# A change to a kernel

A Trainium2 kernel in raw Bass. Each change is traced through the code before it is run; then its result is given, and at the end why.

## The inputs

From the reference program:

~~~python
kernel_name = 'mk_flamingo_gated_d1_seqx_r2_133ca2'
~~~

The reference program's inputs, by name, type and shape:

~~~text
x: float32 [16, 512, 512]
ctx_1024: float32 [16, 512, 512]
mask_SxS2_bk0: bool [512, 512]
g_xattn: float32 [1]
g_ffn: float32 [1]
L0_xattn_Wq: float32 [512, 16, 32]
L0_xattn_Wk: float32 [512, 4, 32]
L0_xattn_Wv: float32 [512, 4, 32]
L0_xattn_Wo: float32 [128, 512]
L0_ffn_gate_w: float32 [512, 8]
L0_ffn_gate_b: float32 [8]
L0_ffn_w1: float32 [8, 512, 2048]
L0_ffn_b1: float32 [8, 2048]
L0_ffn_w2: float32 [8, 2048, 512]
L0_ffn_b2: float32 [8, 512]
~~~

## The kernel

This version passes the check below. Parts that the changes do not touch are left out, as marked.

~~~python
from contextlib import ExitStack
import numpy as np
import concourse.bass as bass
from concourse import mybir
ALU = mybir.AluOpType
ACT = mybir.ActivationFunctionType
AX = mybir.AxisListType
F32 = mybir.dt.float32
F32R = mybir.dt.float32r
I32 = mybir.dt.int32
U32 = mybir.dt.uint32
U8 = mybir.dt.uint8
P = 128
BATCHES, S, D = 16, 512, 512
TOKENS = BATCHES * S
NT = S // P
ND = D // P
QH, KVH, HD = 16, 4, 32
G = QH // KVH
PARTS = P // HD
UNITS = NT * KVH
E, TOP_K, FF = 8, 2, 2048
NF = FF // P
CAP = int(1.25 * TOKENS / E)
CT = CAP // P
ROWS = TOKENS + CAP
EPS = 1e-5
SCALE = float(HD) ** -0.5
MASKED = -3.0e38
FAR = 65536.0
def since(eng, sem, count, passed=None):
    if isinstance(count, int):
        if count > 0:
            eng.wait_ge(sem, count)
    else:
        eng.wait_ge(sem, count)
        if passed is not None:
            eng.sem_inc(passed, 1)
def product(nc, out, w_hi, w_lo, x_hi, x_lo, start, stop):
    nc.tensor.matmul(out, w_lo, x_hi, start=start, stop=False)
    nc.tensor.matmul(out, w_hi, x_lo, start=False, stop=False)
    return nc.tensor.matmul(out, w_hi, x_hi, start=False, stop=stop)
def attention_phase(nc, a):
    with ExitStack() as ctx:
        def sb(name, shape, dt=F32):
            return ctx.enter_context(nc.sbuf_tensor(name, shape, dt))
        def ps(name, shape):
            return ctx.enter_context(nc.psum_tensor(name, shape, F32))
        def sem(name):
            return ctx.enter_context(nc.semaphore(name))
# ... lines 51 to 57 left out
        unused = sb("unused", [P, E * CT, 2], I32)
# ... lines 59 to 86 left out
        row_sum = sb("row_sum", [P, UNITS])
        pT_sb = sb("pT_sb", [P, 2, S])
        inv_sum = sb("inv_sum", [P, KVH])
# ... lines 90 to 105 left out
        before = sb("before", [P, E])
        prior = sb("prior", [P, NT, E])
# ... lines 108 to 115 left out
        slot_i = sb("slot_i", [P, TOP_K, NT], I32)
        token_f = sb("token_f", [P, NT])
        info = sb("info", [P, TOP_K, NT, 2], I32)
        score_ps = ps("score_ps", [P, 2, S])
        pT_ps = ps("pT_ps", [P, 2, S])
        a_ps = ps("a_ps", [P, 2, S])
        y_ps = ps("y_ps", [P, S])
        o_bank = ps("o_bank", [P, S])
        o_ps, oT_ps, logit_ps = o_bank[:, 0:P], y_ps[:, 0:P], y_ps[:, 0:E]
        passed = sem("passed")
        kv_in = sem("kv_in")
        wq_in = sem("wq_in")
        rest_in = sem("rest_in")
        consts_set = sem("consts_set")
        tanh_set = sem("tanh_set")
        prepared = sem("prepared")
        prep_step = sem("prep_step")
        slots_cleared = sem("slots_cleared")
        padded = sem("padded")
        x_in = sem("x_in")
        ctx_in = sem("ctx_in")
        k_out = sem("k_out")
        q_out = sem("q_out")
        k_stacked = sem("k_stacked")
# ... lines 140 to 142 left out
        xn2_out = [sem(f"xn2_out{i}") for i in range(2)]
        routed = sem("routed")
        stats_set = sem("stats_set")
        aggr_set = sem("aggr_set")
# ... lines 147 to 153 left out
        exped = sem("exped")
        turned = sem("turned")
        pT_even = sem("pT_even")
        pT_odd = sem("pT_odd")
        weighed = sem("weighed")
        inv_set = sem("inv_set")
        o_set = sem("o_set")
# ... lines 161 to 173 left out
        gate_step = sem("gate_step")
# ... lines 175 to 179 left out
        A_STEPS = [("c", 0), ("c", 1), ("c", 2), ("c", 3), ("k", 0), ("v", 0),
                   ("x", 0), ("x", 1), ("x", 2), ("x", 3), ("q", 0)]
        NA = len(A_STEPS)
        LO_AT = {j: n for n, j in enumerate(j for j, (what, _) in enumerate(A_STEPS) if what != "v")}
        NLO = len(LO_AT)
        J_K, J_V, J_Q = 4, 5, 10
        LOADS = 6
        NCONST = 13
        PREPARE_AT = {J_K: "kv", J_Q - 3: "q", NA: "rest"}
        GD, GP = 11, 5
        RING = [("A", 0), ("A", 1), ("X", 1), ("A", 2), ("A", 3), ("A", 4), ("A", 5), ("X", 2), ("A", 6),
                ("A", 7), ("A", 8), ("A", 9), ("X", 3), ("A", 10), ("X", 0), ("R", 0)]
        assert len(RING) % 2 == 0
        def ring_bank(user):
            return a_ps[:, RING.index(user) % 2]
        def ring_free(eng, user, b):
            r = RING.index(user)
            while True:
                r -= 2
                what, k = RING[r % len(RING)]
# ... lines 200 to 212 left out
        k_parked, q_parked = (nc.dram_tensor(n, [2, P, S], F32, kind="Internal").ap() for n in ("k_parts", "q_parts"))
# ... lines 214 to 218 left out
        def bodies(emit, eng):
            emit(-1, 1, False, False, True)
            emit(0, 0, True, False, True)
            with eng.Fori(0, (BATCHES - 4) // 2) as i:
                emit(i * 2 + 1, 1, True, True, True)
                emit(i * 2 + 2, 0, True, True, True)
            emit(BATCHES - 3, 1, True, True, True)
            emit(BATCHES - 2, 0, True, True, True)
            emit(BATCHES - 1, 1, True, True, False)
            emit(BATCHES, 0, False, True, False)
        def due(slot, b, par, main, prev, n, first, every=1):
            for at, bb, pp, live in ((slot, b, par, main), (slot + UNITS, b - 1, 1 - par, prev)):
                k, rest = divmod(at - first, every)
                if live and rest == 0 and 0 <= k < n:
                    return k, bb, pp
            return None
        block = ctx.enter_context(nc.Block())
        @block.sync
        def _(sp):
# ... lines 238 to 246 left out
                     (g_raw[:, 0:1], a["g_xattn"].partition_broadcast(P)),
                     (g_raw[:, 1:2], a["g_ffn"].partition_broadcast(P))]
            assert len(loads) == LOADS
            for to, of in loads:
                sp.dma_start(to, of).then_inc(rest_in, 16)
            sp.wait_ge(consts_set, NCONST)
            sp.dma_start(a["slot_table"].rearrange("(n p) c -> p n c", p=P), unused[:]).then_inc(slots_cleared, 16)
            def emit(b, par, main, prev, nxt):
                n = b + 1
                for s in range(UNITS):
                    if isinstance(b, int) and b == 0 and s < (ROWS - TOKENS) // P:
                        sp.dma_start(out_t[TOKENS // P + s], zeros[:]).then_inc(padded, 16)
                        sp.dma_start(tab_t[TOKENS // P + s], zeros[:]).then_inc(padded, 16)
                    if s == 5 and nxt and not (isinstance(n, int) and n == BATCHES - 1):
                        since(sp, a_made, n * NA + 4, passed)
                        sp.dma_start(ctx_sb[:], c_v[n + 1]).then_inc(ctx_in, 16)
                    if s == 6 and nxt and not (isinstance(n, int) and n == BATCHES - 1):
                        since(sp, xn_set, n * NT + NT, passed)
                        sp.dma_start(x_sb[:], x_v[n + 1]).then_inc(x_in, 16)
                    if s == J_K + 1 and nxt:
                        park(n, k_parked, k_flat, J_K, k_out, k_stacked)
                    if s == J_K + 2 and nxt:
                        stack(n, k_stack[1 - par], k_parked, (0, 1, 0, 1), k_out, k_stacked)
                    if s == J_Q + 1 and nxt:
                        park(n, q_parked, q_flat, J_Q, q_out, q_stacked)
                    if s == J_Q + 2 and nxt:
                        stack(n, q_stack[1 - par], q_parked, (0, 0, 1, 1), q_out, q_stacked)
                    if it := due(s, b, par, main, prev, NT, 5, 4):
                        q, bb, _ = it
                        since(sp, x2_set, bb * NT + q - 1, passed)
                        sp.dma_start(x_again[:, q % 2], x_t[bb * NT + q]).then_inc(again_in[q % 2], 16)
                    if it := due(s, b, par, main, prev, NT, 11, 4):
                        q, bb, _ = it
                        since(sp, x2_set, bb * NT + q + 1, passed)
                        sp.dma_start(out_t[bb * NT + q], x2[:, q % 2]).then_inc(x2_out[q % 2], 16)
                    if it := due(s, b, par, main, prev, NT, 13, 4):
                        q, bb, _ = it
                        since(sp, xn2_set, bb * NT + q + 1, passed)
                        sp.dma_start(tab_t[bb * NT + q], xn2[:, q % 2]).then_inc(xn2_out[q % 2], 16)
            def park(n, to, of, j, out, stacked):
                since(sp, stacked, n * (PARTS * 16), passed)
                since(sp, a_hi, n * NA + j + 1, passed)
                since(sp, a_lo, n * NLO + LO_AT[j] + 1, passed)
                for part in range(2):
                    sp.dma_start(to[part], of[part][:].bitcast(F32)).then_inc(out, 16)
            def stack(n, to, of, parts, out, stacked):
                since(sp, out, (n + 1) * 32, passed)
                for g, part in enumerate(parts):
                    sp.dma_start(to[g * HD:(g + 1) * HD].bitcast(F32),
                                 of[part].rearrange("(h p) s -> p h s", p=HD)).then_inc(stacked, 16)
            bodies(emit, sp)
            sp.wait_ge(padded, 16 * 2 * ((ROWS - TOKENS) // P))
            for i in range(2):
                sp.wait_ge(x2_out[i], 16 * BATCHES * NT // 2)
                sp.wait_ge(xn2_out[i], 16 * BATCHES * NT // 2)
        @block.gpsimd
        def _(pool):
            nc.gpsimd.memset(ident[:], 0.0).then_inc(consts_set, 1)
            pool.wait_ge(consts_set, 1)
            nc.gpsimd.affine_select(out=ident[:], in_=ident[:], compare_op=ALU.not_equal, fill=1.0, base=0,
                                    pattern=[[-1, P]], channel_multiplier=1).then_inc(consts_set, 1)
            nc.gpsimd.memset(minus_half[:], -0.5).then_inc(consts_set, 1)
            nc.gpsimd.memset(unused[:], 0).then_inc(consts_set, 1)
            nc.gpsimd.memset(upto[:], 1.0).then_inc(consts_set, 1)
            nc.gpsimd.memset(zeros[:], 0.0).then_inc(consts_set, 1)
            nc.gpsimd.memset(ones[:], 1.0).then_inc(consts_set, 1)
            nc.gpsimd.memset(before[:], 0.0).then_inc(consts_set, 1)
            nc.gpsimd.iota(expert_no[:], [[1, E]], base=0, channel_multiplier=0,
                           allow_small_or_imprecise_dtypes=True).then_inc(consts_set, 1)
            nc.gpsimd.iota(slot_base[:], [[CAP, E]], base=-1, channel_multiplier=0,
                           allow_small_or_imprecise_dtypes=True).then_inc(consts_set, 1)
            nc.gpsimd.iota(token_f[:], [[P, NT]], base=0, channel_multiplier=1,
                           allow_small_or_imprecise_dtypes=True).then_inc(consts_set, 1)
            pool.wait_ge(consts_set, 11)
            nc.gpsimd.affine_select(out=upto[:], in_=upto[:], compare_op=ALU.is_ge, fill=0.0, base=0,
                                    pattern=[[1, P]], channel_multiplier=-1).then_inc(consts_set, 1)
            nc.gpsimd.iota(unused[:, :, 0].rearrange("p (e t) -> p e t", e=E), [[0, E], [P, CT]], base=TOKENS,
                           channel_multiplier=1).then_inc(consts_set, 1)
            def layernorm_scale(r, sh, mean, var, half, chain, done):
                nc.gpsimd.tensor_scalar(r, var, EPS, None, ALU.add).then_inc(chain, 1)
                nc.gpsimd.tensor_scalar(sh, mean, -1.0, None, ALU.mult).then_inc(chain, 1)
                since(pool, chain, done + 2, passed)
                nc.gpsimd.tensor_tensor(r, r, half, ALU.pow).then_inc(chain, 1)
                since(pool, chain, done + 3, passed)
                nc.gpsimd.tensor_tensor(sh, sh, r, ALU.mult).then_inc(chain, 1)
                since(pool, chain, done + 4, passed)
            def emit(b, par, main, prev, nxt):
                n = b + 1
                for s in range(UNITS):
# ... lines 336 to 355 left out
                    if it := due(s, b, par, main, prev, 1, 28):
# ... lines 357 to 363 left out
                        for t in range(NT):
                            nc.gpsimd.tensor_tensor(prior[:, t + 1] if t < NT - 1 else before[:], prior[:, t],
                                                    either[:, t], ALU.add)\
                                .then_inc(before_step, 1)
                            since(pool, before_step, bb * NT + t + 1, passed)
                    if it := due(s, b, par, main, prev, 1, 30):
                        _, bb, _ = it
                        since(pool, gate_step, (bb + 1) * GD + 6, passed)
                        for k in range(TOP_K):
                            nc.gpsimd.tensor_copy(info[:, k, :, 0], token_f[:]).then_inc(info_step, 1)
                        nc.gpsimd.tensor_scalar(info[:, 0, :, 1].bitcast(F32), share[:], g_tanh[:, 1:2], None,
                                                ALU.mult).then_inc(info_step, 1)
                        nc.gpsimd.tensor_tensor(ratio[:], ratio[:], share[:], ALU.mult).then_inc(gate_pool, 1)
                        since(pool, gate_pool, bb * GP + 4, passed)
                        nc.gpsimd.tensor_scalar(info[:, 1, :, 1].bitcast(F32), ratio[:], g_tanh[:, 1:2], None,
                                                ALU.mult).then_inc(info_step, 1)
                        since(pool, info_step, bb * 4 + 4, passed)
                        nc.gpsimd.tensor_scalar(token_f[:], token_f[:], float(S), None, ALU.add).then_inc(gate_pool, 1)
                    if it := due(s, b, par, main, prev, 1, 31):
                        _, bb, _ = it
                        since(pool, gate_step, (bb + 1) * GD + GD, passed)
                        if isinstance(bb, int) and bb == 0:
                            pool.wait_ge(slots_cleared, 16)
                        for k in range(TOP_K):
                            for t in range(NT):
                                nc.gpsimd.indirect_dma_start(
                                    out=a["slot_table"], out_offset=bass.IndirectOffsetOnAxis(
                                        ap=slot_i[:, k, t:t + 1], axis=0),
                                    in_=info[:, k, t, :], in_offset=None,
                                    bounds_check=E * CAP - 1, oob_is_err=False).then_inc(routed, 16)
                        since(pool, routed, (bb + 1) * (TOP_K * NT * 16), passed)
            bodies(emit, pool)
        @block.scalar
        def _(act):
            def emit(b, par, main, prev, nxt):
                n = b + 1
                for s in range(UNITS):
                    if it := due(s, b, par, main, prev, UNITS, 1):
                        u, bb, _ = it
                        act.wait_ge(masked, bb * UNITS + u + 1)
                        nc.scalar.activation(probs[:, u % 4], probs[:, u % 4], ACT.Exp, bias=row_min[:, u % 4],
                                             scale=-1.0, accum_out=row_sum[:, u:u + 1]).then_inc(exped, 1)
                    if isinstance(b, int) and b < 0 and s == NA:
                        act.wait_ge(rest_in, 16 * LOADS)
                        nc.scalar.activation(g_tanh[:], g_raw[:], ACT.Tanh).then_inc(tanh_set, 1)
                    if nxt and s < NA:
                        what, k = A_STEPS[s]
                        bank = ring_bank(("A", s))
                        act.wait_ge(a_made, n * NA + s + 1)
                        if what in "cx":
                            since(act, a_made, (n - 1) * NA + (J_V if what == "c" else J_Q) + 1)
                            to = (cT if what == "c" else xT)[0][:, k]
                        elif what == "v":
                            to = v_sb[1 - par][:].rearrange("p t e -> p (t e)")
                        else:
                            since(act, k_out if what == "k" else q_out, n * 32)
                            to = (k_flat if what == "k" else q_flat)[0][:]
                        nc.scalar.activation(to, bank, ACT.Copy).then_inc(a_hi, 1)
                    if it := due(s, b, par, main, prev, NT, 8, 4):
                        q, bb, _ = it
                        act.wait_ge(oT_made, bb * NT + q + 1)
                        since(act, y_made, bb * NT + q)
                        nc.scalar.activation(oT_hi[:], oT_ps, ACT.Copy).then_inc(oT_hi_set, 1)
                    if it := due(s, b, par, main, prev, NT, 13, 4):
                        q, bb, pp = it
                        act.wait_ge(xn2T_made, bb * NT + q + 1)
                        since(act, logits_made, bb * NT + q)
                        nc.scalar.activation(xn2T[:].rearrange("p c t -> p (c t)"), ring_bank(("X", q)), ACT.Copy)\
                            .then_inc(xn2T_set, 1)
                    if (it := due(s, b, par, main, prev, UNITS, 2)) and it[0] % 2 == 1:
                        u, bb, _ = it
                        act.wait_ge(turned, bb * UNITS + u + 1)
                        since(act, weighed, bb * UNITS + u - 1)
                        nc.scalar.activation(pT_sb[:, 1], pT_ps[:, 1], ACT.Copy).then_inc(pT_odd, 1)
                    if it := due(s, b, par, main, prev, 1, 29):
                        _, bb, _ = it
                        act.wait_ge(gate_pool, bb * GP + 3)
                        nc.scalar.activation(ratio[:], gap[:], ACT.Exp).then_inc(ratio_set, 1)
            bodies(emit, act)
        @block.vector
        def _(dve):
            prep = [0]
            def then(ins):
                prep[0] += 1
                ins.then_inc(prep_step, 1)
                dve.wait_ge(prep_step, prep[0])
            def split(*parts):
                for raw, hi, lo in parts:
                    last = nc.vector.tensor_copy(hi[:], raw[:])
                then(last)
                for raw, hi, lo in parts:
                    last = nc.vector.tensor_tensor(lo[:], raw[:], hi[:].bitcast(F32), ALU.subtract)
                return last
            def prepare(step):
# ... lines 458 to 468 left out
                else:
                    dve.wait_ge(tanh_set, 1)
                    dve.wait_ge(rest_in, 16 * LOADS)
                    then(nc.vector.tensor_scalar(wo_raw[:], wo_raw[:], g_tanh[:, 0:1], None, ALU.mult))
                    split((wo_raw, wo_hi, wo_lo)).then_inc(gate_step, GD)
                    nc.vector.tensor_scalar(mask_bias[:], mask_u8[:], 1.0, -MASKED, ALU.subtract, ALU.mult)\
                        .then_inc(prepared, 1)
                    dve.wait_ge(prepared, 3)
                    dve.wait_ge(consts_set, NCONST)
            def emit(b, par, main, prev, nxt):
                n = b + 1
                for s in range(UNITS):
                    if it := due(s, b, par, main, prev, NT, 7, 4):
                        q, bb, _ = it
                        m = bb * NT + q
                        dve.wait_ge(weighed, bb * UNITS + 4 * q + 4)
                        since(dve, oT_made, m)
                        nc.vector.reciprocal(inv_sum[:], row_sum[:, 4 * q:4 * q + 4]).then_inc(inv_set, 1)
                        dve.wait_ge(inv_set, m + 1)
                        nc.vector.tensor_tensor(
                            o_sb[:].rearrange("p (h e) -> p h e", h=KVH),
                            o_ps.rearrange("p (h e) -> p h e", h=KVH),
                            inv_sum[:].unsqueeze(2).to_broadcast([P, KVH, HD]), ALU.mult).then_inc(o_set, 1)
                    if it := due(s, b, par, main, prev, NT, 10, 4):
                        q, bb, _ = it
                        m = bb * NT + q
# ... lines 495 to 498 left out
                        nc.vector.tensor_tensor(x2[:, q % 2], y_ps[:], x_again[:, q % 2], ALU.add).then_inc(x2_set, 1)
                    if isinstance(b, int) and b < 0 and s in PREPARE_AT:
                        prepare(PREPARE_AT[s])
                    if main:
# ... lines 503 to 507 left out
                    if nxt and s in LO_AT:
                        what, k = A_STEPS[s]
                        hi, lo = {"c": cT, "x": xT, "k": k_flat, "q": q_flat}[what]
                        if what in "cx":
                            hi, lo = hi[:, k], lo[:, k]
                        else:
                            hi, lo = hi[:], lo[:]
                        dve.wait_ge(a_hi, n * NA + s + 1)
                        nc.vector.tensor_tensor(lo, ring_bank(("A", s)), hi.bitcast(F32), ALU.subtract)\
                            .then_inc(a_lo, 1)
                    if it := due(s, b, par, main, prev, NT, 8, 4):
                        q, bb, _ = it
                        dve.wait_ge(oT_hi_set, bb * NT + q + 1)
                        nc.vector.tensor_tensor(oT_lo[:], oT_ps, oT_hi[:].bitcast(F32), ALU.subtract)\
                            .then_inc(oT_lo_set, 1)
                    if nxt and 1 <= s <= NT:
                        since(dve, stats_set, n * NT + s, passed)
                        since(dve, ln_step, n * 4, passed)
                        nc.vector.bn_aggr(mean_var[:, s - 1], stats[:, s - 1]).then_inc(aggr_set, 1)
                    if it := due(s, b, par, main, prev, NT, 10, 4):
                        q, bb, _ = it
                        dve.wait_ge(x2_set, bb * NT + q + 1)
                        nc.vector.bn_stats(stats2[:], x2[:, q % 2]).then_inc(stats2_set, 1)
                    if (it := due(s, b, par, main, prev, UNITS, 2)) and it[0] % 2 == 0:
                        u, bb, _ = it
                        dve.wait_ge(turned, bb * UNITS + u + 1)
                        since(dve, weighed, bb * UNITS + u - 1)
                        nc.vector.tensor_copy(pT_sb[:, 0], pT_ps[:, 0]).then_inc(pT_even, 1)
                    if it := due(s, b, par, main, prev, NT, 15, 4):
                        q, bb, _ = it
                        dve.wait_ge(logits_made, bb * NT + q + 1)
                        nc.vector.tensor_tensor(logits[:, q], logit_ps, gate_b[:], ALU.add).then_inc(logits_set, 1)
                    if it := due(s, b, par, main, prev, NT, 10, 4):
                        q, bb, _ = it
                        m = bb * NT + q
# ... lines 543 to 548 left out
                    if it := due(s, b, par, main, prev, 1, 27):
# ... lines 550 to 559 left out
                        dve.wait_ge(gate_step, g + 2)
                        nc.vector.tensor_copy(best_f[:], best_no[:, :, 0:TOP_K]).then_inc(gate_step, 1)
                        dve.wait_ge(gate_step, g + 3)
                        for k in range(TOP_K):
# ... lines 564 to 567 left out
                    if it := due(s, b, par, main, prev, 1, 30):
                        _, bb, _ = it
                        g = (bb + 1) * GD
                        dve.wait_ge(ratio_set, bb + 1)
                        nc.vector.tensor_scalar(denom[:], ratio[:], 1.0, None, ALU.add).then_inc(gate_step, 1)
                        dve.wait_ge(gate_step, g + 5)
                        nc.vector.reciprocal(share[:], denom[:]).then_inc(gate_step, 1)
                    if it := due(s, b, par, main, prev, 1, 31):
                        _, bb, _ = it
# ... lines 577 to 585 left out
                        dve.wait_ge(gate_step, g + 8)
                        for k in range(TOP_K):
                            last = nc.vector.tensor_tensor(picked[:, k], chosen[:, k], slot_e[:], ALU.mult)
                        last.then_inc(gate_step, 1)
                        dve.wait_ge(gate_step, g + 9)
                        nc.vector.tensor_reduce(slot_f[:], picked[:], AX.X, ALU.add).then_inc(gate_step, 1)
                        dve.wait_ge(gate_step, g + 10)
                        nc.vector.tensor_copy(slot_i[:], slot_f[:]).then_inc(gate_step, 1)
            bodies(emit, dve)
        @block.tensor
        def _(pe):
            pe.wait_ge(consts_set, 2)
            def turn(to, of):
                return nc.tensor.transpose(to, of, ident[:])
            def prepare(n, par, j):
                what, k = A_STEPS[j]
# ... lines 602 to 611 left out
                else:
                    through = 4 if what in "kv" else 10
                    pe.wait_ge(a_hi, n * NA + through)
                    pe.wait_ge(a_lo, n * NLO + sum(i < through for i in LO_AT))
                    w_hi, w_lo = w_split[what]
# ... lines 617 to 628 left out
            def emit(b, par, main, prev, nxt):
                n = b + 1
                for s in range(UNITS):
                    if isinstance(b, int) and b < 0 and s < NA and A_STEPS[s][0] in "kq":
                        pe.wait_ge(prepared, 1 if A_STEPS[s][0] == "k" else 2)
                    if isinstance(b, int) and b == 0 and s == 0:
                        pe.wait_ge(prepared, 3)
                        pe.wait_ge(consts_set, NCONST)
                    if main:
                        q, h = divmod(s, KVH)
# ... lines 639 to 642 left out
                        nc.tensor.matmul(score_ps[:, s % 2], q_stack[par][:, h, q * P:(q + 1) * P], k_stack[par][:, h],
                                         start=True, stop=True).then_inc(scored, 1)
                    if nxt and s < NA:
                        prepare(n, 1 - par, s)
                    if it := due(s, b, par, main, prev, UNITS, 2):
                        u, bb, _ = it
                        pe.wait_ge(exped, bb * UNITS + u + 1)
                        since(pe, pT_odd if u % 2 else pT_even, bb * (UNITS // 2) + u // 2)
                        for t in range(NT):
                            last = turn(pT_ps[:, u % 2, t * P:(t + 1) * P], probs[:, u % 4, t * P:(t + 1) * P])
                        last.then_inc(turned, 1)
                    if it := due(s, b, par, main, prev, NT, 8, 4):
                        q, bb, _ = it
                        m = bb * NT + q
                        pe.wait_ge(o_set, m + 1)
                        since(pe, x2_set, m)
                        since(pe, logits_set, m - 1)
                        turn(oT_ps, o_sb[:]).then_inc(oT_made, 1)
                    if it := due(s, b, par, main, prev, NT, 9, 4):
                        q, bb, _ = it
                        m = bb * NT + q
                        pe.wait_ge(oT_hi_set, m + 1)
                        pe.wait_ge(oT_lo_set, m + 1)
                        product(nc, y_ps[:], oT_hi[:], oT_lo[:], wo_hi[:], wo_lo[:], True, True).then_inc(y_made, 1)
                    if it := due(s, b, par, main, prev, NT, 13, 4):
                        q, bb, pp = it
# ... lines 669 to 674 left out
                    if it := due(s, b, par, main, prev, NT, 15, 4):
# ... lines 676 to 678 left out
                        y_count = bb * NT + q + 2
                        pe.wait_ge(x2_set, min(y_count, BATCHES * NT) if isinstance(y_count, int) else y_count)
                        for c in range(ND):
                            last = nc.tensor.matmul(logit_ps, xn2T[:, c], gate_w[:, c],
# ... lines 683 to 692 left out
                    if it := due(s, b, par, main, prev, UNITS, 3):
                        u, bb, pp = it
                        q, h = divmod(u, KVH)
                        pe.wait_ge(pT_odd if u % 2 else pT_even, bb * (UNITS // 2) + u // 2 + 1)
                        if u == 0:
                            pe.wait_ge(a_hi, bb * NA + J_V + 1)
                        if h == 0:
                            since(pe, o_set, bb * NT + q)
# ... lines 701 to 706 left out
def expert_phase(nc, a):
    with ExitStack() as ctx:
        def sb(name, shape, dt=F32):
            return ctx.enter_context(nc.sbuf_tensor(name, shape, dt))
        def ps(name, shape):
            return ctx.enter_context(nc.psum_tensor(name, shape, F32))
        def sem(name):
            return ctx.enter_context(nc.semaphore(name))
        BLOCKS = [(0, 4), (4, 7), (7, 10)]
        NB = len(BLOCKS)
        STEPS = NB * NF
        WIDE = max(t1 - t0 for t0, t1 in BLOCKS)
# ... lines 719 to 722 left out
        x_rows = sb("x_rows", [P, 2, D])
# ... lines 724 to 728 left out
        y_sb = sb("y_sb", [P, WIDE, D])
# ... lines 730 to 732 left out
        take = sb("take", [P, CT, 2], I32)
# ... lines 734 to 736 left out
        t_ps = ps("t_ps", [P, 2, D])
        passed = sem("passed2")
# ... lines 739 to 742 left out
        b2_in = sem("b2_in")
        take_in = sem("take_in")
        give_in = sem("give_in")
        staged_in = [sem(f"staged_in{i}") for i in range(2)]
        w_hi_set = sem("w_hi_set")
        w_lo_set = sem("w_lo_set")
        gathered = [sem(f"gathered{i}") for i in range(2)]
        x_turned = sem("x_turned")
        xT_hi_set = sem("xT2_hi_set")
        xT_lo_set = sem("xT2_lo_set")
        h_made = sem("h_made")
        h_set = sem("h_set")
        h_lo_set = sem("h_lo_set")
        stepped = sem("stepped")
# ... lines 757 to 763 left out
        def block_of(t):
            return next(i for i, (t0, t1) in enumerate(BLOCKS) if t0 <= t < t1)
        TURNS = {4: (0, 7), 7: (0, 8), 10: (0, 9), 19: (1, 0), 22: (1, 1), 25: (1, 2), 28: (1, 3),
                 35: (1, 4), 38: (1, 5), 41: (1, 6)}
        EARLY = BLOCKS[0][1]
        AHEAD = 3
        def turn_at(g, e, first, last):
            if first and 1 <= g < 4:
                return e, EARLY + g - 1
            if g in TURNS:
                later, t = TURNS[g]
                if not (later and last):
                    return e + later, t
            return None
        def refills_at(g, e, first, last):
            if first and g + AHEAD < NF:
                return e, g + AHEAD
            if not first and g < 2:
                return e, NF - 2 + g
            if not last and g >= STEPS - NF + 2:
                return e + 1, g - (STEPS - NF + 2)
            return None
        def experts(emit, eng):
            emit(0, True, False)
            with eng.Fori(1, E - 1) as e:
                emit(e, False, False)
            emit(E - 1, False, True)
        def uses(i, e, blk):
            return e * sum(i < t1 - t0 for t0, t1 in BLOCKS) + sum(i < t1 - t0 for t0, t1 in BLOCKS[:blk])
        block = ctx.enter_context(nc.Block())
        @block.sync
        def _(sp):
            def stage(e, f):
                since(sp, w_lo_set, e * NF + f - 1, passed)
                sp.dma_start(staged[:, f % 2, 0:D].rearrange("p (c m) -> p c m", c=ND), w1_v[e, f])\
                    .then_inc(staged_in[f % 2], 16)
                sp.dma_start(staged[:, f % 2, D:2 * D], w2_v[e, f]).then_inc(staged_in[f % 2], 16)
            sp.dma_start(take[:], slots_v[0]).then_inc(take_in, 16)
            stage(0, 0)
            stage(0, 1)
            sp.dma_start(b1_rows[:], a["b1"].rearrange("e (f m) -> (e f) m", m=P)).then_inc(b1_in, 16)
            stage(0, 2)
            def emit(e, first, last):
                for g in range(STEPS):
                    if g == 3:
                        for i in range(WIDE):
                            since(sp, added[i], uses(i, e, 0) * 16, passed)
                        sp.dma_start(give[:], slots_v[e]).then_inc(give_in, 16)
                        since(sp, y_set, e * CT, passed)
                        sp.dma_start(b2[:], a["b2"][e].partition_broadcast(P)).then_inc(b2_in, 16)
                    if g == 6 and not last:
                        for i in range(2):
                            since(sp, gathered[i], (e + 1) * (CT // 2 * 16), passed)
                        sp.dma_start(take[:], slots_v[e + 1]).then_inc(take_in, 16)
                    if of := refills_at(g, e, first, last):
                        stage(*of)
            experts(emit, sp)
            for i in range(WIDE):
                sp.wait_ge(added[i], uses(i, E, 0) * 16)
        @block.gpsimd
        def _(pool):
            nc.gpsimd.memset(ident[:], 0.0).then_inc(ident_set, 1)
            pool.wait_ge(ident_set, 1)
            nc.gpsimd.affine_select(out=ident[:], in_=ident[:], compare_op=ALU.not_equal, fill=1.0, base=0,
                                    pattern=[[-1, P]], channel_multiplier=1).then_inc(ident_set, 1)
            def gather(e, t):
                since(pool, take_in, (e + 1) * 16, passed)
                since(pool, x_turned, e * CT + t - 1, passed)
                nc.gpsimd.indirect_dma_start(
                    out=x_rows[:, t % 2], out_offset=None, in_=a["xn2_table"],
                    in_offset=bass.IndirectOffsetOnAxis(ap=take[:, t, 0:1], axis=0)).then_inc(gathered[t % 2], 16)
            for t in range(EARLY + 2):
                gather(0, t)
            def emit(e, first, last):
                for g in range(STEPS):
                    if of := turn_at(g, e, first, last):
                        ee, t = of
                        if t + 2 < CT:
                            gather(ee, t + 2)
                        elif not last:
                            gather(ee + 1, t + 2 - CT)
                    if g % NF == 2 and (g > 2 or not first):
                        scatter_block(*((e, g // NF - 1) if g > 2 else (e - 1, NB - 1)))
            def scatter_block(e, blk):
                t0, t1 = BLOCKS[blk]
                since(pool, give_in, (e + 1) * 16, passed)
                if blk == 0:
                    for i in range(WIDE):
                        since(pool, added[i], uses(i, e, 0) * 16, passed)
                for i in range(t1 - t0):
                    since(pool, y_weighed, e * CT + t0 + i + 1, passed)
                    nc.gpsimd.indirect_dma_start(
                        out=a["out"], out_offset=bass.IndirectOffsetOnAxis(ap=give[:, t0 + i, 0:1], axis=0),
                        in_=y_sb[:, i], in_offset=None, compute_op=ALU.add).then_inc(added[i], 16)
            experts(emit, pool)
            scatter_block(E - 1, NB - 1)
        @block.scalar
        def _(act):
            act.wait_ge(b1_turned, 1)
            nc.scalar.activation(b1T[:], t_ps[:, 1, 0:P], ACT.Copy).then_inc(b1_set, 1)
            def x_high(e, t):
                act.wait_ge(x_turned, e * CT + t + 1)
                since(act, h_made, (e - 1) * STEPS + NF * (block_of(t) + 1))
                nc.scalar.activation(xT_hi[:, t].rearrange("p c t -> p (c t)"), t_ps[:, t % 2], ACT.Copy)\
                    .then_inc(xT_hi_set, 1)
            def w_high(e, f):
                act.wait_ge(staged_in[f % 2], (e * (NF // 2) + f // 2 + 1) * 32)
                since(act, stepped, (e - 1) * STEPS + (NB - 1) * NF + f + 1)
                nc.scalar.activation(w_hi[:, f], staged[:, f % 2], ACT.Copy).then_inc(w_hi_set, 1)
            def weigh_block(e, blk):
                t0, t1 = BLOCKS[blk]
                act.wait_ge(give_in, (e + 1) * 16)
                for i in range(t1 - t0):
                    act.wait_ge(y_set, e * CT + t0 + i + 1)
                    nc.scalar.activation(y_sb[:, i], y_sb[:, i], ACT.Copy,
                                         scale=give[:, t0 + i, 1:2].bitcast(F32)).then_inc(y_weighed, 1)
            for t in range(4):
                x_high(0, t)
            for f in range(AHEAD):
                w_high(0, f)
            def emit(e, first, last):
                for g in range(STEPS):
                    blk, f = divmod(g, NF)
                    n = (BLOCKS[blk][1] - BLOCKS[blk][0]) * P
                    since(act, h_made, e * STEPS + g + 1, passed)
                    since(act, stepped, e * STEPS + g - 1, passed)
                    bias = b1T[:, bass.ds(e * NF + f, 1)]
                    nc.scalar.activation(h[:, g % 2, 0:n], h_ps[:, g % 2, 0:n], ACT.Relu, bias=bias)
                    nc.scalar.activation(h_hi[:, g % 2, 0:n], h_ps[:, g % 2, 0:n], ACT.Relu, bias=bias)\
                        .then_inc(h_set, 1)
                    if of := turn_at(g, e, first, last):
                        x_high(*of)
                    if of := refills_at(g, e, first, last):
                        w_high(*of)
                    if f == 1 and (g > 1 or not first):
                        weigh_block(*((e, blk - 1) if blk else (e - 1, NB - 1)))
            experts(emit, act)
            weigh_block(E - 1, NB - 1)
        @block.vector
        def _(dve):
            def x_low(e, t):
                dve.wait_ge(xT_hi_set, e * CT + t + 1)
                nc.vector.tensor_tensor(xT_lo[:, t].rearrange("p c t -> p (c t)"), t_ps[:, t % 2],
                                        xT_hi[:, t].rearrange("p c t -> p (c t)").bitcast(F32), ALU.subtract)\
                    .then_inc(xT_lo_set, 1)
            def w_low(e, f):
                dve.wait_ge(w_hi_set, e * NF + f + 1)
                nc.vector.tensor_tensor(w_lo[:, f], staged[:, f % 2], w_hi[:, f].bitcast(F32), ALU.subtract)\
                    .then_inc(w_lo_set, 1)
            def bias_block(e, blk):
                t0, t1 = BLOCKS[blk]
                dve.wait_ge(b2_in, (e + 1) * 16)
                for i in range(t1 - t0):
                    if t0 + i < t1 - 1:
                        dve.wait_ge(y_made, e * (CT - NB) + t0 - blk + i + 1)
                    else:
                        dve.wait_ge(stepped, e * STEPS + (blk + 1) * NF)
                    since(dve, added[i], uses(i, e, blk) * 16)
                    nc.vector.tensor_tensor(y_sb[:, i], y_ps[:, i], b2[:], ALU.add).then_inc(y_set, 1)
            for t in range(4):
                x_low(0, t)
            for f in range(AHEAD):
                w_low(0, f)
            def emit(e, first, last):
                for g in range(STEPS):
                    blk, f = divmod(g, NF)
                    n = (BLOCKS[blk][1] - BLOCKS[blk][0]) * P
                    dve.wait_ge(h_set, e * STEPS + g + 1)
                    nc.vector.tensor_tensor(h_lo[:, g % 2, 0:n], h[:, g % 2, 0:n], h_hi[:, g % 2, 0:n].bitcast(F32),
                                            ALU.subtract).then_inc(h_lo_set, 1)
                    if of := turn_at(g, e, first, last):
                        x_low(*of)
                    if of := refills_at(g, e, first, last):
                        w_low(*of)
                    if f == 0 and (g > 0 or not first):
                        bias_block(*((e, blk - 1) if blk else (e - 1, NB - 1)))
            experts(emit, dve)
            bias_block(E - 1, NB - 1)
        @block.tensor
        def _(pe):
            pe.wait_ge(ident_set, 2)
            pe.wait_ge(b1_in, 16)
            nc.tensor.transpose(t_ps[:, 1, 0:P], b1_rows[:], ident[:]).then_inc(b1_turned, 1)
            pe.wait_ge(b1_set, 1)
            def turn(e, t):
                pe.wait_ge(gathered[t % 2], (e * (CT // 2) + t // 2 + 1) * 16)
                since(pe, xT_lo_set, e * CT + t - 1)
                for c in range(ND):
                    last = nc.tensor.transpose(t_ps[:, t % 2, c * P:(c + 1) * P], x_rows[:, t % 2, c * P:(c + 1) * P],
                                               ident[:])
                last.then_inc(x_turned, 1)
            def first_product(e, g):
                blk, f = divmod(g, NF)
                t0, t1 = BLOCKS[blk]
                if blk == 0:
                    pe.wait_ge(w_lo_set, e * NF + f + 1)
                if f == 0:
                    pe.wait_ge(xT_lo_set, e * CT + t1)
                since(pe, h_set, e * STEPS + g - 1)
                for c in range(ND):
                    w = slice(c * P, (c + 1) * P)
                    last = product(nc, h_ps[:, g % 2, 0:(t1 - t0) * P], w_hi[:, f, w], w_lo[:, f, w],
                                   xT_hi[:, t0:t1, c], xT_lo[:, t0:t1, c], c == 0, c == ND - 1)
                last.then_inc(h_made, 1)
            def second_product(e, g):
                blk, f = divmod(g, NF)
                t0, t1 = BLOCKS[blk]
                pe.wait_ge(h_lo_set, e * STEPS + g + 1)
                for i in range(t1 - t0):
                    if f == 0:
                        b0, b1 = BLOCKS[blk - 1]
                        since(pe, y_set, (e if blk else e - 1) * CT + min(b0 + i + 1, b1))
                    t = slice(i * P, (i + 1) * P)
                    last = product(nc, y_ps[:, i], h_hi[:, g % 2, t], h_lo[:, g % 2, t],
                                   w_hi[:, f, D:2 * D], w_lo[:, f, D:2 * D], f == 0, f == NF - 1)
                    if f == NF - 1 and i < t1 - t0 - 1:
                        last.then_inc(y_made, 1)
                last.then_inc(stepped, 1)
            for t in range(EARLY):
                turn(0, t)
            def emit(e, first, last):
                for g in range(STEPS):
                    first_product(e, g)
                    if of := turn_at(g, e, first, last):
                        turn(*of)
                    if g > 0:
                        second_product(e, g - 1)
                    elif not first:
                        second_product(e - 1, STEPS - 1)
            experts(emit, pe)
            second_product(E - 1, STEPS - 1)
TABLE_KIND = "Internal"
def build(nc, a):
    attention_phase(nc, a)
    expert_phase(nc, a)
_INS = {"x": "x", "ctx": "ctx_1024", "mask": "mask_SxS2_bk0", "g_xattn": "g_xattn", "g_ffn": "g_ffn",
# ... lines 1000 to 1002 left out
def kernel(**inputs):
# ... lines 1004 to 1007 left out
    for name, of in _INS.items():
        v = np.ascontiguousarray(inputs[of])
        arrays[f"in_{name}"] = v
        a[name] = nc.dram_tensor(f"in_{name}", v.shape, mybir.dt.from_np(v.dtype), kind="ExternalInput").ap()
    a["out"] = nc.dram_tensor("out_rows", [ROWS, D], F32, kind="ExternalOutput").ap()
    a["xn2_table"] = nc.dram_tensor("xn2_table", [ROWS, D], F32, kind=TABLE_KIND).ap()
    a["slot_table"] = nc.dram_tensor("slot_table", [E * CAP, 2], I32, kind=TABLE_KIND).ap()
# ... lines 1015 to 1018 left out
~~~

## The check

Each version is built for the chip and then run in the instruction-level simulator with its race detector on. The run must end, and the outputs must be finite and agree with the reference within bounds. A version can fail by a data race, a semaphore race, a deadlock, NaN or inf, wrong values, a read of memory that it has not written, or a refusal by the build. The simulator fills memory that was never written with NaN and refuses most reads of bytes that still belong to an earlier tile. The race detector takes semaphore waits and drains, with what follows from them, as order. Queue order serves between TensorE's matmuls and transposes, except in the row-tile case below; on another engine it does not order a compute instruction's write after an earlier compute instruction's read, whatever the distance. It also counts as data races, when nothing orders them, two engines on one PSUM bank and 32-partition quadrant, reads included; two matmuls from different row tiles of one tiling mode into one bank and quadrant; and two Pool instructions in which different Q7 cores both read or both write the same 16 partitions, the cores being counted from each operand's start partition. A wait on an engine's compute instruction covers its earlier compute instructions. Most reads of SBUF or PSUM bytes last written under another tensor's name are refused, padding included.

## Change 1, to the kernel above

~~~diff
--- before.py
+++ after.py
@@ -130,7 +130,6 @@
         tanh_set = sem("tanh_set")
         prepared = sem("prepared")
         prep_step = sem("prep_step")
-        slots_cleared = sem("slots_cleared")
         padded = sem("padded")
         x_in = sem("x_in")
         ctx_in = sem("ctx_in")
@@ -185,7 +184,7 @@
         J_K, J_V, J_Q = 4, 5, 10
         LOADS = 6
         NCONST = 13
-        PREPARE_AT = {J_K: "kv", J_Q - 3: "q", NA: "rest"}
+        PREPARE_AT = {1: "kv", J_K: "q", NA: "rest"}
         GD, GP = 11, 5
         RING = [("A", 0), ("A", 1), ("X", 1), ("A", 2), ("A", 3), ("A", 4), ("A", 5), ("X", 2), ("A", 6),
                 ("A", 7), ("A", 8), ("A", 9), ("X", 3), ("A", 10), ("X", 0), ("R", 0)]
@@ -250,7 +249,6 @@
             for to, of in loads:
                 sp.dma_start(to, of).then_inc(rest_in, 16)
             sp.wait_ge(consts_set, NCONST)
-            sp.dma_start(a["slot_table"].rearrange("(n p) c -> p n c", p=P), unused[:]).then_inc(slots_cleared, 16)
             def emit(b, par, main, prev, nxt):
                 n = b + 1
                 for s in range(UNITS):
@@ -322,6 +320,8 @@
                                     pattern=[[1, P]], channel_multiplier=-1).then_inc(consts_set, 1)
             nc.gpsimd.iota(unused[:, :, 0].rearrange("p (e t) -> p e t", e=E), [[0, E], [P, CT]], base=TOKENS,
                            channel_multiplier=1).then_inc(consts_set, 1)
+            pool.wait_ge(consts_set, NCONST)
+            nc.gpsimd.dma_start(a["slot_table"].rearrange("(n p) c -> p n c", p=P), unused[:]).then_inc(routed, 16)
             def layernorm_scale(r, sh, mean, var, half, chain, done):
                 nc.gpsimd.tensor_scalar(r, var, EPS, None, ALU.add).then_inc(chain, 1)
                 nc.gpsimd.tensor_scalar(sh, mean, -1.0, None, ALU.mult).then_inc(chain, 1)
@@ -369,6 +369,7 @@
                     if it := due(s, b, par, main, prev, 1, 30):
                         _, bb, _ = it
                         since(pool, gate_step, (bb + 1) * GD + 6, passed)
+                        since(pool, routed, 16 + bb * (TOP_K * NT * 16), passed)
                         for k in range(TOP_K):
                             nc.gpsimd.tensor_copy(info[:, k, :, 0], token_f[:]).then_inc(info_step, 1)
                         nc.gpsimd.tensor_scalar(info[:, 0, :, 1].bitcast(F32), share[:], g_tanh[:, 1:2], None,
@@ -383,7 +384,7 @@
                         _, bb, _ = it
                         since(pool, gate_step, (bb + 1) * GD + GD, passed)
                         if isinstance(bb, int) and bb == 0:
-                            pool.wait_ge(slots_cleared, 16)
+                            pool.wait_ge(routed, 16)
                         for k in range(TOP_K):
                             for t in range(NT):
                                 nc.gpsimd.indirect_dma_start(
@@ -391,8 +392,8 @@
                                         ap=slot_i[:, k, t:t + 1], axis=0),
                                     in_=info[:, k, t, :], in_offset=None,
                                     bounds_check=E * CAP - 1, oob_is_err=False).then_inc(routed, 16)
-                        since(pool, routed, (bb + 1) * (TOP_K * NT * 16), passed)
             bodies(emit, pool)
+            pool.wait_ge(routed, 16 + BATCHES * (TOP_K * NT * 16))
         @block.scalar
         def _(act):
             def emit(b, par, main, prev, nxt):
@@ -430,11 +431,11 @@
                         since(act, logits_made, bb * NT + q)
                         nc.scalar.activation(xn2T[:].rearrange("p c t -> p (c t)"), ring_bank(("X", q)), ACT.Copy)\
                             .then_inc(xn2T_set, 1)
-                    if (it := due(s, b, par, main, prev, UNITS, 2)) and it[0] % 2 == 1:
+                    if (it := due(s, b, par, main, prev, UNITS, 2)) and it[0] % 2 == 0:
                         u, bb, _ = it
                         act.wait_ge(turned, bb * UNITS + u + 1)
                         since(act, weighed, bb * UNITS + u - 1)
-                        nc.scalar.activation(pT_sb[:, 1], pT_ps[:, 1], ACT.Copy).then_inc(pT_odd, 1)
+                        nc.scalar.activation(pT_sb[:, 0], pT_ps[:, 0], ACT.Copy).then_inc(pT_even, 1)
                     if it := due(s, b, par, main, prev, 1, 29):
                         _, bb, _ = it
                         act.wait_ge(gate_pool, bb * GP + 3)
@@ -482,9 +483,8 @@
                         q, bb, _ = it
                         m = bb * NT + q
                         dve.wait_ge(weighed, bb * UNITS + 4 * q + 4)
+                        dve.wait_ge(inv_set, m + 1)
                         since(dve, oT_made, m)
-                        nc.vector.reciprocal(inv_sum[:], row_sum[:, 4 * q:4 * q + 4]).then_inc(inv_set, 1)
-                        dve.wait_ge(inv_set, m + 1)
                         nc.vector.tensor_tensor(
                             o_sb[:].rearrange("p (h e) -> p h e", h=KVH),
                             o_ps.rearrange("p (h e) -> p h e", h=KVH),
@@ -520,6 +520,11 @@
                         dve.wait_ge(oT_hi_set, bb * NT + q + 1)
                         nc.vector.tensor_tensor(oT_lo[:], oT_ps, oT_hi[:].bitcast(F32), ALU.subtract)\
                             .then_inc(oT_lo_set, 1)
+                    if it := due(s, b, par, main, prev, NT, 6, 4):
+                        q, bb, _ = it
+                        dve.wait_ge(exped, bb * UNITS + 4 * q + 4)
+                        since(dve, o_set, bb * NT + q)
+                        nc.vector.reciprocal(inv_sum[:], row_sum[:, 4 * q:4 * q + 4]).then_inc(inv_set, 1)
                     if nxt and 1 <= s <= NT:
                         since(dve, stats_set, n * NT + s, passed)
                         since(dve, ln_step, n * 4, passed)
@@ -528,11 +533,11 @@
                         q, bb, _ = it
                         dve.wait_ge(x2_set, bb * NT + q + 1)
                         nc.vector.bn_stats(stats2[:], x2[:, q % 2]).then_inc(stats2_set, 1)
-                    if (it := due(s, b, par, main, prev, UNITS, 2)) and it[0] % 2 == 0:
+                    if (it := due(s, b, par, main, prev, UNITS, 2)) and it[0] % 2 == 1:
                         u, bb, _ = it
                         dve.wait_ge(turned, bb * UNITS + u + 1)
                         since(dve, weighed, bb * UNITS + u - 1)
-                        nc.vector.tensor_copy(pT_sb[:, 0], pT_ps[:, 0]).then_inc(pT_even, 1)
+                        nc.vector.tensor_copy(pT_sb[:, 1], pT_ps[:, 1]).then_inc(pT_odd, 1)
                     if it := due(s, b, par, main, prev, NT, 15, 4):
                         q, bb, _ = it
                         dve.wait_ge(logits_made, bb * NT + q + 1)
@@ -590,6 +595,7 @@
                         dve.wait_ge(gate_step, g + 9)
                         nc.vector.tensor_reduce(slot_f[:], picked[:], AX.X, ALU.add).then_inc(gate_step, 1)
                         dve.wait_ge(gate_step, g + 10)
+                        since(dve, routed, 16 + bb * (TOP_K * NT * 16))
                         nc.vector.tensor_copy(slot_i[:], slot_f[:]).then_inc(gate_step, 1)
             bodies(emit, dve)
         @block.tensor
@@ -747,6 +753,7 @@
         w_hi_set = sem("w_hi_set")
         w_lo_set = sem("w_lo_set")
         gathered = [sem(f"gathered{i}") for i in range(2)]
+        first_in = sem("first_in")
         x_turned = sem("x_turned")
         xT_hi_set = sem("xT2_hi_set")
         xT_lo_set = sem("xT2_lo_set")
@@ -788,6 +795,8 @@
             with eng.Fori(1, E - 1) as e:
                 emit(e, False, False)
             emit(E - 1, False, True)
+        def gathers_to(e, t):
+            return e * (CT // 2) + t // 2 + 1 - EARLY // 2
         def uses(i, e, blk):
             return e * sum(i < t1 - t0 for t0, t1 in BLOCKS) + sum(i < t1 - t0 for t0, t1 in BLOCKS[:blk])
         block = ctx.enter_context(nc.Block())
@@ -813,7 +822,7 @@
                         sp.dma_start(b2[:], a["b2"][e].partition_broadcast(P)).then_inc(b2_in, 16)
                     if g == 6 and not last:
                         for i in range(2):
-                            since(sp, gathered[i], (e + 1) * (CT // 2 * 16), passed)
+                            since(sp, gathered[i], gathers_to(e, CT - 2 + i) * 16, passed)
                         sp.dma_start(take[:], slots_v[e + 1]).then_inc(take_in, 16)
                     if of := refills_at(g, e, first, last):
                         stage(*of)
@@ -832,7 +841,12 @@
                 nc.gpsimd.indirect_dma_start(
                     out=x_rows[:, t % 2], out_offset=None, in_=a["xn2_table"],
                     in_offset=bass.IndirectOffsetOnAxis(ap=take[:, t, 0:1], axis=0)).then_inc(gathered[t % 2], 16)
-            for t in range(EARLY + 2):
+            pool.wait_ge(take_in, 16)
+            for t in range(EARLY):
+                nc.gpsimd.indirect_dma_start(
+                    out=y_sb[:, t], out_offset=None, in_=a["xn2_table"],
+                    in_offset=bass.IndirectOffsetOnAxis(ap=take[:, t, 0:1], axis=0)).then_inc(first_in, 16)
+            for t in range(EARLY, EARLY + 2):
                 gather(0, t)
             def emit(e, first, last):
                 for g in range(STEPS):
@@ -945,11 +959,15 @@
             pe.wait_ge(b1_in, 16)
             nc.tensor.transpose(t_ps[:, 1, 0:P], b1_rows[:], ident[:]).then_inc(b1_turned, 1)
             pe.wait_ge(b1_set, 1)
-            def turn(e, t):
-                pe.wait_ge(gathered[t % 2], (e * (CT // 2) + t // 2 + 1) * 16)
+            def turn(e, t, early=False):
+                if early:
+                    pe.wait_ge(first_in, EARLY * 16)
+                else:
+                    pe.wait_ge(gathered[t % 2], gathers_to(e, t) * 16)
                 since(pe, xT_lo_set, e * CT + t - 1)
                 for c in range(ND):
-                    last = nc.tensor.transpose(t_ps[:, t % 2, c * P:(c + 1) * P], x_rows[:, t % 2, c * P:(c + 1) * P],
+                    last = nc.tensor.transpose(t_ps[:, t % 2, c * P:(c + 1) * P],
+                                               (y_sb[:, t] if early else x_rows[:, t % 2])[:, c * P:(c + 1) * P],
                                                ident[:])
                 last.then_inc(x_turned, 1)
             def first_product(e, g):
@@ -980,7 +998,7 @@
                         last.then_inc(y_made, 1)
                 last.then_inc(stepped, 1)
             for t in range(EARLY):
-                turn(0, t)
+                turn(0, t, early=True)
             def emit(e, first, last):
                 for g in range(STEPS):
                     first_product(e, g)
~~~

### Trace

1. The hunks, in order.
- `slots_cleared` goes.
- `PREPARE_AT` moves "kv" from s=4 to s=1 and "q" from s=7 to s=4.
- The `slot_table` fill moves from SP to Pool and increments `routed`.
- Pool slot 30 gains a `routed` wait. Slot 31 loses its closing wait, and a wait follows `bodies`.
- Even `pT` copies go to ACT, odd ones to DVE.
- The reciprocal into `inv_sum` moves from slot 7 to slot 6 on DVE.
- DVE waits on `routed` before writing `slot_i`.
- Expert phase: `first_in` and `gathers_to` are new. Tiles 0..3 of expert 0 are gathered into `y_sb`, and `turn` reads them there.

2. `PREPARE_AT`. Keys are 1, 4 and 11, in the same order kv, q, rest, so `prepared` still reaches 1, 2, 3 in turn. PE waits for 1 at s=4 and for 2 at s=10. Could DVE now block at s=1 in a cycle? The preparation takes loaded weights; its body is partly left out, so its precise waits are not visible. The printed SP loads are issued ahead of `bodies` and need nothing from DVE. The A steps that need DVE (`a_lo`) merely start after that load. Nothing printed forms a cycle.

3. Table fill on Pool. The constants count as ident 1, select 2, `minus_half` 3, `unused` 4, `upto` 5, `zeros` 6, `ones` 7, `before` 8, three iotas 11, select 12, iota 13. `pool.wait_ge(consts_set, NCONST)` therefore covers both writes of `unused`. CAP is 1280 and CT 10, so the DMA has 128 × 80 = 10240 runs of 8 bytes. Is that too many for the software ring? The Trainium skill's debugging page warns of descriptor overflow in the 16 KiB per partition carveout on the Pool queue. Spread over 16 engines, this is 640 descriptors plus one per side, 641 × 16 = 10256 bytes, under 16384 if one partition serves one engine. No dtype changes, and both views have the same shape. The size suspicion does not lead to a failure, though the page gives no exact rule.

4. `routed` values. The fill gives 16; a batch gives 2 × 4 × 16 = 128. For bb=0, Pool waits for 16 at slot 30 and again at slot 31, so the fill has landed before any scatter. After batch 0 the total is 144. For bb=1 the slot-30 wait is `16 + bb * 128` = 144, the whole of what is outstanding. For bb=15 it is 1936, and the final wait is 16 + 2048 = 2064. Can different increments meet a wait? Each value is the full sum of all DMAs issued by then, and the next scatter cannot be issued until Pool has passed it. The skill's DMA page warns against intermediate counts of shared semaphores; none is used.

5. Buffers once guarded by the removed wait. `info` is read by the scatters; its four writes all follow the new slot-30 wait. `slot_i` is also read by them; `since(dve, routed, 16 + bb * (TOP_K * NT * 16))` stands just before `tensor_copy(slot_i...)`. At bb=0 that is 16; at bb=1 it is 144, so the previous offsets have been consumed. Pool's batch-bb scatters wait for `gate_step` (bb+1)*11+11, which this copy completes, so they cannot increment ahead of the DVE wait. The fill and the previous scatters need nothing from that copy either, so no deadlock. `token_f` is copied into `info` rather than read by DMA. At the end the Pool wait covers the table before the expert phase's `slots_v` loads.

6. `pT` swap. At u=0 ACT reads bank `pT_ps[:, 0]` after `turned` ≥ 1, and writes `pT_sb[:, 0]` with `pT_even`. PE's next turn into that bank, u=2, waits for `pT_even` 1. At u=1 DVE uses bank 1 and `pT_odd` 1. At u=14 of bb, `weighed` ≥ bb*16+13 covers unit 12, the former reader of `pT_sb[:, 0]`. The weighing still picks the semaphore by parity. Names and counts agree, and both destinations remain F32.

7. Did the swap lose an indirect order? DVE's main lines are partly left out; if they reuse `probs[:, s % 4]`, unit s-4 must have been turned. For even s, DVE has copied unit s-3 at s-1, giving `turned` through s-3. For odd s, it copied unit s-4 at s-2. Both cover s-4. ACT's write of `v_sb[1 - par]` at s=5 follows its own wait on `a_made` n*11+6, and PE issued the last weighing of batch b-1 at s=2, before that step; the wait covers it. ACT also waited at s=4 for `weighed` b*16+1.

8. Progress. At s=8, PE turns unit 6 using `exped` from ACT's s=7, then ACT copies at s=8 after its oT copy, whose `oT_made` PE issues after the unit turn. PE's weighing of unit 5 takes DVE's s=7 copy. No engine waits for a later place in the ring of four.

9. Reciprocal. Slot 4q+6 waits for `exped` bb*16+4q+4, issued by ACT at slot 4q+4, so all four `row_sum` columns exist. The overwrite hazard on `inv_sum` asks for the previous multiply: `since(dve, o_set, bb * NT + q)`; for q=1 that is bb*4+1, issued at slot 7, before slot 10. The multiply waits for `inv_set` m+1 and still for `weighed`. Could the next batch's exponentials overwrite `row_sum` early? For q=3 the reciprocal runs at s=2 of the next body; column 12 needs `masked` from DVE at s=12, which covers it.

10. Early gathers. `take_in` ≥ 16 precedes four indirect DMAs into `y_sb[:, 0..3]`; WIDE is 4, so they fit. Each row is D=512 floats, fully written. PE waits for `first_in` 4 × 16 = 64, the total, so every tile has landed. `gather(0, 4)` waits for `x_turned` 3 and `gather(0, 5)` for 4; the early turns need `first_in` and, from tile 2 on, `xT_lo_set` of earlier tiles, and nothing from these two gathers, so this proceeds.

11. Counts. `gathers_to(0, 4)` = 2+1-2 = 1 and (0, 9) = 3; (1, 0) = 5+1-2 = 4; (7, 9) = 35+3 = 38. Each parity has 3 gathers in expert 0 and 5 after. SP at g=6 waits for e*5+3, the complete total for that expert. Does that cover the `take` reads of the first four gathers? Yes: `first_in` orders PE, PE's `x_turned` orders Pool's gather of tile 4, and its `gathered` orders SP.

12. `y_sb` reuse. DVE's first bias write at i=0 waits for `y_made` 1, and i=3 for `stepped` 16. PE issues both after the early transposes, and a wait covers that engine's earlier instructions. The `added` wait is zero there, which suits data that was never scattered.

13. Weighing. No printed access is left without order, and no count misses. The riskiest new access is DVE's rewrite of `slot_i`, with scatters left in flight; the `since(dve, routed, ...)` line closes it. The remaining doubt lies in the left-out preparation lines and the 10240-run Pool DMA. The forecast is a pass.

Verdict before the run: it passes the check (chance of passing: 86 in 100).

### Result

The version passed the check.

## Why change 1 passed

A near version failed with a data race:

~~~text
RaceCondition: Single-core race (core 0)
WRITE(slot_i) without proper synchronization with prior op READ(slot_i) that updates routed to 16, but this WRITE only waited on routed >= 0.
Prior Instruction I-845 :  PL DMACopy out=[dt.int32@slot_table_set:[[2, 10240], [1, 2]]] in=[dt.int32@info_set:[[16, 128], [1, 2]], dt.int32@slot_i_set:[[8, 128], [1, 1]], R[Pool_val_10239_843]] queue=qPoolDynamic mode=Copy oob_is_err=False cce_op=AluOpType.bypass single_packet=False ant_dge_precooked=False  update:S[routed]+=16
[cut]
~~~

From that version to this one (the hunks that bear on the fault; 4 others are left out):

~~~diff
--- before.py
+++ after.py
@@ -323,4 +321,6 @@
             nc.gpsimd.iota(unused[:, :, 0].rearrange("p (e t) -> p e t", e=E), [[0, E], [P, CT]], base=TOKENS,
                            channel_multiplier=1).then_inc(consts_set, 1)
+            pool.wait_ge(consts_set, NCONST)
+            nc.gpsimd.dma_start(a["slot_table"].rearrange("(n p) c -> p n c", p=P), unused[:]).then_inc(routed, 16)
             def layernorm_scale(r, sh, mean, var, half, chain, done):
                 nc.gpsimd.tensor_scalar(r, var, EPS, None, ALU.add).then_inc(chain, 1)
@@ -370,5 +370,5 @@
                         _, bb, _ = it
                         since(pool, gate_step, (bb + 1) * GD + 6, passed)
-                        since(pool, routed, bb * (TOP_K * NT * 16), passed)
+                        since(pool, routed, 16 + bb * (TOP_K * NT * 16), passed)
                         for k in range(TOP_K):
                             nc.gpsimd.tensor_copy(info[:, k, :, 0], token_f[:]).then_inc(info_step, 1)
@@ -596,4 +596,5 @@
                         nc.vector.tensor_reduce(slot_f[:], picked[:], AX.X, ALU.add).then_inc(gate_step, 1)
                         dve.wait_ge(gate_step, g + 10)
+                        since(dve, routed, 16 + bb * (TOP_K * NT * 16))
                         nc.vector.tensor_copy(slot_i[:], slot_f[:]).then_inc(gate_step, 1)
             bodies(emit, dve)
~~~

The easiest break is `slot_i`, which the scatters read through `out_offset` after Pool has only issued them. Removing `since(pool, routed, (bb + 1) * (TOP_K * NT * 16), passed)` leaves them in flight when DVE rewrites it for the next batch.

`since(dve, routed, 16 + bb * (TOP_K * NT * 16))` now stands directly before the `slot_i` copy. The fill adds 16 and each batch 8 × 16 = 128, so bb=1 waits for 144, the full count. The skill's DMA page accepts only a full count as landed.

The near version lacked that DVE line. Its message names the `slot_i` write against scatter I-845's read, with `routed` awaited only at 0. Its Pool wait at slot 30, `bb * (TOP_K * NT * 16)`, guards the `info` writes, and no printed DVE wait follows from it before the `slot_i` write: `ratio_set` hangs on `gate_pool` at `bb * GP + 3`, while the fourth increment comes after that Pool wait.

In the starting kernel the removed wait ended the batch on Pool, and later `gate_pool` increments likely carried it through ACT's `ratio_set` to DVE; those lines are partly left out. The deciding rule comes from the message: another engine's write needs a wait that covers the DMA's read.

The trace in hindsight. The forecast was right. Step 5 decided it: it placed the DVE wait before the copy and checked 16 and 144.

Step 4 is false in "again at slot 31": slot 31 falls at s=15 of the next body, and for bb=0 that is the `Fori` body with `b = i * 2 + 1`, so `bb` is a loop expression, `isinstance(bb, int)` fails and no wait is emitted. The slot-30 wait at 16 still orders the fill, as does DVE's wait for 16 before the `slot_i` copy, whose `gate_step` count Pool awaits at slot 31.

Steps 2, 7 and 9 leaned on left-out preparation and masking lines, and step 3 on a guessed ring layout. The pass settles these doubts for the check only; the ring on a chip is not run.

To carry over. When a wait for in-flight indirect DMAs is moved or removed, check every operand they read, offsets as well as data, and for each engine that rewrites one find the full-count wait, its own or another engine's that later increments carry to it. Check also that a guard on `isinstance(bb, int)` is ever true in the body where it runs.
